# A change to a kernel

A Trainium2 kernel in raw Bass. Each change is traced through the code before it is run; then its result is given, and at the end why.

## The inputs

From the reference program:

~~~python
kernel_name = 'mk_gnn_preln_d4_gnn_r8_3bf275'
~~~

The reference program's inputs, by name, type and shape:

~~~text
x: float32 [6250, 64]
src: int32 [200000]
dst: int32 [200000]
edge_type_8: int32 [200000]
edge_weight: float32 [200000]
L0_gnn_w1: float32 [64, 64]
L0_gnn_b1: float32 [64]
L0_gnn_w2: float32 [64, 64]
L0_gnn_b2: float32 [64]
L1_gnn_W1: float32 [128, 64]
L1_gnn_b1: float32 [64]
L1_gnn_W2: float32 [64, 64]
L1_gnn_b2: float32 [64]
L2_gnn_W_self: float32 [64, 64]
L2_gnn_b_self: float32 [64]
L2_gnn_W_neigh: float32 [64, 64]
L2_gnn_b_neigh: float32 [64]
L3_gnn_basis1: float32 [4, 64, 64]
L3_gnn_comp1: float32 [8, 4]
L3_gnn_root1: float32 [64, 64]
L3_gnn_bias1: float32 [64]
L3_gnn_basis2: float32 [4, 64, 64]
L3_gnn_comp2: float32 [8, 4]
L3_gnn_root2: float32 [64, 64]
L3_gnn_bias2: float32 [64]
~~~

## The kernel

This version passes the check below. Parts that the changes do not touch are left out, as marked.

~~~python
import concourse.bass as bass
from concourse import mybir
from contextlib import ExitStack
N = 6250
E = 200000
D = 64
T = 8
NB = 4
P = 128
J = 50
NPAD = P * J
ST = 2
GH = 2
G = ST * GH
SH = P * GH
SC = ST * SH
K = 8
KD = 4
NI = -(-E // (SC * K))
NS = NI * K
EP = NS * SC
EH = EP // ST
NCH = NS * G
# ... lines 24 to 26 left out
HB = 16
HQ = 2
# ... lines 29 to 46 left out
MIDROW = (EH - SH * 2) * ST + (P - 1) * 2 * G + G + GH - 1
def gnn_kernel(nc, x, src, dst, typ, wgt, dst_row, prev_row, typ_row,
# ... lines 49 to 63 left out
    group_d = nc.dram_tensor("node_group_rows", [NS, P], f16).ap()
    sums_d = nc.dram_tensor("slot_sums", [NPAD + SLOTS, AW], f32).ap()
    with ExitStack() as ctx:
# ... lines 67 to 70 left out
        src_i = sb("src_i", [P, NCH + K * G], i32)
        srct_i = sb("srct_i", [P, NCH + K * G], i32)
# ... lines 73 to 105 left out
        grp = sb("node_groups", [P, NS])
        nodes = sb("nodes_in_groups", [P, NS])
        grp_id = sb("group_ids", [P, JA, P], f16)
        node_id = sb("node_ids", [P, JB])
        grows = sb("group_rows", [P, K, P], f16)
        picked = sb("picked_nodes", [P, D, JB])
        ident = sb("ident", [P, P])
# ... lines 113 to 119 left out
        pair = sb("pair", [P, ST])
# ... lines 121 to 130 left out
        idx = sb("idx", [P, K, G], i32)
        gat = sb("gat", [P, K, GH, ST, D])
        flags = sb("flags", [P, 2, KD, SH], bf16)
        keep = flags[:, 0, :, :]
        typb = flags[:, 1, :, :]
        keep8 = flags[:, :, :, :].rearrange("p r k n -> p (r k) n")
        dmp = sb("dmp", [P, KD, ST, GH, D])
        scn = sb("scn", [P, 2, SH])
        group_t = scn[:, :, :].rearrange("p b n -> p (b n)")[0:NS // 4, 0:2 * P].bitcast(f16)
        row_h = sb("row_half", [P, J])
        row_u = sb("row_edge", [P, J])
        row_q = sb("row_pair", [P, J])
        row_k = sb("row_superchunk", [P, J])
        cross = sb("cross", [P, J])
        mid = sb("mid", [P, D])
        share = sb("share", [P, JG, D])
        crow = [sb(f"crow{n}", [P, P]) for n in range(2)]
        oh = sb("oh", [P, 2, HB // HQ, P, HQ], f16)
        ol = sb("ol", [P, 2, HB // HQ, CW, HQ], f16)
        fst = sb("first_targets", [CP, CK])
        fst_k = sb("first_steps", [CP, CK])
        fst_g = sb("first_groups", [CP, HB])
        fst_u = sb("first_places", [CP, HB])
        chunk_n = sb("chunk_numbers", [CP, CK])
        step_n = sb("step_numbers", [P, NGRP])
        place_n = sb("place_in_window", [P, 1])
        mk, nx, sc_c, sc_w, sc_t = (sb(f"steps_{n}", [P, NGRP]) for n in ("marked", "next", "chunk", "window", "trash"))
        chunk_i = sb("chunk_index", [P, NGRP], i32)
        slot_i = sb("slot_index", [P, NGRP, 2], i32)
        keep_t = sb("keep_transposed", [NGRP, P], bf16)
        klm = sb("masked_sources", [P, CH])
        keys = sb("step_keys", [P, 3, P], f16)
        slr = sb("slot_rows", [P, 2, AW])
        slt = sb("slot_scans", [AW, 2, P])
        chk = gat[:, 0:2, :, :, :].rearrange("p k g t d -> p (k g t d)")
        cst = gat[:, :, :, :, :].rearrange("p (b x) g t d -> p b (x g t d)", b=2)
        srw = dmp[:, 0:2, :, :, :].rearrange("p k t g d -> p k (t g d)")[:, :, 0:AW]
        cuts = [KD * G * AW] + [2 * G * D] * 2 + [2 * SH] * 5
        shared = sb("shared", [P, max(sum(cuts), 2 * 5 * T * D)])
        at = [sum(cuts[:n]) for n in range(len(cuts))]
        axe = shared[:, 0:cuts[0]].rearrange("p (k t g d) -> p k t g d", k=KD, t=ST, g=GH)
        axf, axl = (shared[:, a:a + c].rearrange("p (b g t d) -> p b g t d", b=2, g=GH, t=ST)
                    for a, c in zip(at[1:3], cuts[1:3]))
        fil, fit, tpr, hsm, zed = (shared[:, a:a + c].rearrange("p (b n) -> p b n", b=2)
                              for a, c in zip(at[3:], cuts[3:]))
        ysl = shared[:, 0:2 * 5 * T * D].rearrange("p (b j n) -> p b j n", b=2, j=5)
        wprod = shared[:, 0:T * NB * D].rearrange("p (t b o) -> p t b o", t=T, b=NB)
        row_t = shared[:, 0:NCH]
        keep_r = shared[:, NCH:NCH + NCH // 2].bitcast(bf16)
# ... lines 180 to 186 stand in the diff
            return ps[:, 1024 * n:1024 * n + JG * D]
        s_edge = sem("edges_loaded")
        s_x = sem("x_loaded")
        s_row = sem("rows_loaded")
        s_w = sem("weights_loaded")
        s_const = sem("constants_made")
        s_zs = sem("zero_tiles_made")
        s_zero = sem("spread_table_zeroed")
        s_rowd = sem("flag_rows_written")
        s_flag = sem("flag_rows_made")
        s_v = sem("vector_chain")
        s_oh = sem("source_onehots_made")
        s_hist = sem("source_batches_counted")
        s_fst = sem("first_targets_loaded")
        s_split = sem("sources_split")
        s_fld = sem("edge_fields_made")
        s_foh = sem("first_onehots_made")
        s_fmk = sem("first_steps_marked")
        s_mkc = sem("marks_copied")
        s_stp = sem("steps_summed")
        s_val = sem("slot_rows_chosen")
        s_sel = sem("slot_rows_spread")
        s_tbl = sem("step_tables_made")
        s_kpt = sem("step_keeps_made")
        s_kpd = sem("step_keeps_written")
        s_kpl = sem("step_keeps_loaded")
        s_ctt = sem("chunk_fields_transposed")
        s_cte = sem("chunk_fields_kept")
        s_ctd = [sem(f"chunk_table_written{b}") for b in range(2)]
        s_x3 = sem("features_split")
        s_chk = sem("chunk_rows_gathered")
        s_klm = sem("sources_masked")
        s_kt = sem("step_keys_transposed")
        s_key = sem("step_keys_kept")
        s_soh = sem("step_onehots_made")
        s_stb = sem("step_banks_multiplied")
        s_acc = sem("step_banks_kept")
        s_blk = sem("blocks_multiplied")
        s_sum = sem("block_terms_summed")
# ... lines 226 to 251 left out
        s_gat = [sem(f"rows_gathered{k}") for k in range(K)]
        s_scl = sem("rows_scaled")
        s_turn = sem("rows_transposed")
        s_scan = sem("superchunks_scanned")
        s_back = sem("scans_transposed_back")
        s_evac = sem("scan_rows_evacuated")
        s_dump = [sem(f"scan_rows_dumped{h}") for h in range(KD // 2)]
        s_keep = [sem(f"keep_loaded{h}") for h in range(KD // 2)]
        s_axe = [sem(f"spread_rows_loaded{h}") for h in range(KD // 2)]
# ... lines 261 to 286 left out
        s_go_pe = sem("products_begun")
        s_fin = sem("result_ready")
        s_out = sem("result_written")
        MLP = 1
        PADDED = [s for s in range(NS - K, NS) if EH + s * SH >= E]
# ... lines 292 to 294 left out
        IDXF = NS + K
        def nth(q):
            return q - 1
# ... lines 298 to 330 left out
        def since(eng, semaphore, value):
            if not isinstance(value, int) or value > 0:
                eng.wait_ge(semaphore, value)
        def steps(eng, count, per, body, lag=0, tail=0):
# ... lines 335 to 337 left out
            with eng.Fori(PEEL, count - tail) as i:
                for k in range(per):
                    body(i * per + k, i, k, lambda n: True)
            for i in range(count - tail, count):
                for k in range(per):
                    body(per * i + k, i, k, lambda n: True)
            for k in range(lag):
                body(per * count + k, count, k, lambda n, k=k: n > k)
        def eights(eng, body, lag=0, tail=0):
            def unit(c, n, live):
                body(c * K + n, c, n, live)
            for n in range(K):
                unit(0, n, lambda m, n=n: n >= m)
            with eng.Fori(1, NI - tail) as c:
                for n in range(K):
                    unit(c, n, lambda m: True)
            for c in range(NI - tail, NI):
                for n in range(K):
                    unit(c, n, lambda m: True)
            for n in range(lag):
                unit(NI, n, lambda m, n=n: m > n)
        def lagged(c, n, lag):
            return (c if n >= lag else c - 1), (n - lag) % K
        def flags_loaded(q, h, i):
            return 32 * (nth(q) * NI + (NI if q > MLP else 0) + i)
# ... lines 363 to 374 left out
        def by_dma(q, n):
            return G - (n in BY_PRODUCT[q]), (GH - (n in BY_PRODUCT[q])) * (NS - K + n in PADDED)
        def gathered(q, s, c, n):
            done = sum(NI * by_dma(o, n)[0] - by_dma(o, n)[1] for o in range(1, q))
            per, left_out = by_dma(q, n)
            return 16 * (done + (c + 1) * per - left_out * is_at(s, NS - K + n))
# ... lines 381 to 383 left out
        def place(s, c, n, ahead):
            c1, n1 = c + (n + ahead) // K, (n + ahead) % K
            return s + ahead, c1, n1, not isinstance(s, int) or s + ahead < NS
        def product_bank(q, n):
            return bank(7 if q == MLP else 6 + n % 2, JB * D)
        def picked_until(q, c, n):
            if q == MLP:
                return products_until(q, c, n)
            return products_until(q, c, n - 1) if n else products_until(q, c, 0) - (K - 1 in BY_PRODUCT[q])
# ... lines 393 to 400 left out
        def _(sp):
# ... lines 402 to 427 left out
            for h in range(ST):
# ... lines 429 to 433 left out
            for t in range(ST):
                for a in range(4):
                    n = 4 * t + a
                    sp.wait_ge(s_cte, 2 * n + 2)
                    rows = ctab[(t * NS + a * (NS // 4)) * 2:(t * NS + (a + 1) * (NS // 4)) * 2, :]
                    sp.dma_start(rows.rearrange("(s u) n -> s (u n)", u=2), cst[0:NS // 4, n % 2, :]).then_inc(s_ctd[n % 2], 16)
# ... lines 440 to 457 left out
            def load_flags(s, h, n_rows, w):
                slots = keep8[:, KD * h:KD * h + KD, :] if n_rows == 1 else flags[:, :, 2 * h:2 * h + 2, :]
                for n in range(ST):
                    row = flags_d[0:n_rows, bass.ds(n * EH + s * SH, w * SH)][None, :, :].to_broadcast([D, n_rows, w * SH])
# ... lines 462 to 465 left out
                    sp.dma_start(to, row).then_inc(s_keep[h], 16)
# ... lines 467 to 470 left out
            def load_groups(c, h):
                rows = group_d[bass.ds(c * K + h * KD, KD), :].rearrange("k e -> (k e)")[None, :].to_broadcast([P, KD * P])
                sp.dma_start(grows[:, KD * h:KD * h + KD, :].rearrange("p k e -> p (k e)"), rows).then_inc(s_grl[h], 16)
            def edge_pass(q):
                if BY_PRODUCT[q]:
                    sp.wait_ge(s_grd, 16)
                    since(sp, s_msk, products_until(q, 0, 0))
# ... lines 478 to 481 left out
                for h in range(2):
# ... lines 483 to 485 left out
                    else:
                        load_flags(KD * h, h, 1, KD)
                def within(s):
                    return not isinstance(s, int) or s < NS
                def step(s, c, n, live):
                    if q != MLP and n % KD == 0 and live(KD) and within(s + KD):
                        sp.wait_ge(s_scan, nth(q) * NS + s)
                        load_flags(s + KD, 1 - n // KD, 1, KD)
                    if q == MLP and n % 2 == 0 and within(s + KD):
                        sp.wait_ge(s_axc, s + 2)
                        load_spread(s + KD, n // 2 % 2)
                    if q == MLP and n % 2 and within(s - 1 + KD):
                        sp.wait_ge(s_scan, nth(q) * NS + s + 1)
                        load_flags(s - 1 + KD, n // 2 % 2, 2, 2)
                    if BY_PRODUCT[q] and n % KD == KD - 1 and (not isinstance(c, int) or c + 1 < NI):
                        since(sp, s_msk, products_until(q, c, n + 1))
                        load_groups(c + 1, n // KD)
                eights(sp, step, 0, 1)
# ... lines 504 to 518 left out
            for h in range(KD // 2):
                sp.wait_ge(s_keep[h], flags_loaded(NPASS, h, 0))
            sp.wait_ge(s_out, 16 * NG)
        @block.gpsimd
        def _(pool):
# ... lines 524 to 535 left out
            nc.gpsimd.memset(ident[:, :], 0.0)
            nc.gpsimd.memset(lower[:, :], 0.0).then_inc(s_const, 1)
            pool.wait_ge(s_const, 1)
            nc.gpsimd.affine_select(out=ident[:, :], in_=ident[:, :], compare_op=ALU.not_equal, fill=1.0,
# ... lines 540 to 551 left out
            for n in range(ST):
# ... lines 553 to 595 left out
            for b in range(2):
                pool.wait_ge(s_ctd[b], 16 * 2 * ST)
# ... lines 598 to 606 left out
            def edge_pass(q):
# ... lines 608 to 613 left out
                def step(s, c, k, live):
                    pool.wait_ge(s_idx, nth(q) * IDXF + s + 1)
                    since(pool, s_turn, nth(q) * NS + s - (K - 1))
                    pool.sem_inc(s_go_pool, 1)
                    for g in range(G):
                        if any(is_at(s, unit) for unit in PADDED) and g % ST == ST - 1:
                            continue
                        if k in BY_PRODUCT[q] and g == G - 1:
                            continue
                        nc.gpsimd.indirect_dma_start(gat[:, k, g // ST, g % ST, :], None, table[:, :],
                                                     bass.IndirectOffsetOnAxis(ap=idx[:, k, g:g + 1], axis=0)
                                                     ).then_inc(s_gat[k], 16)
                eights(pool, step, tail=1)
                for h in range(KD // 2):
# ... lines 628 to 643 left out
        def _(act):
# ... lines 645 to 651 left out
            roots = [0]
            def root(c=slice(0, J)):
                roots[0] += 1
                act.wait_ge(s_sq, roots[0])
                nc.scalar.activation(st[1][:, c], st[0][:, c], ACT.Sqrt).then_inc(s_rt, 1)
            def keep_transposed(name, g):
                c = ORDER_T.index((name, g))
                act.wait_ge(s_lt, c + 1)
                since(act, s_lm, features_used(c))
                nc.scalar.copy(tsl[:, c % 2, :], wide(c % 2)).then_inc(s_lc, 1)
            def typed(m, g, some=range(JG)):
                for j in range(g * JG + some[0], g * JG + some[-1] + 1):
                    act.wait_ge(s_ym, m * J + j + 1)
                    y = j // 5
                    since(act, s_yd[y % 2], 16 * (m * NG + y // 2))
                    nc.scalar.copy(ysl[:, y % 2, j % 5, :], bank(4 + j % 2)).then_inc(s_ya, 1)
            def group(g):
                return slice(g * JG, g * JG + JG)
            def edge_pass(q):
                lag = 3 if q == MLP else 1
                def step(s, c, n, live):
                    b, k = n % 2, n % KD
                    if q == MLP and live(0):
                        act.wait_ge(s_axe[k // 2], 16 * (c * 2 + n // KD + 1))
                        since(act, s_turn, nth(q) * NS + s - 1)
                        for to, first in ((axf, 0), (axl, T)):
                            last = nc.scalar.copy(to[:, b, :, :, :].rearrange("p g t d -> p t g d"),
                                                  axe[:, k, :, :, first:first + D])
                        last.then_inc(s_axc, 1)
                    if q == MLP and live(2):
                        act.wait_ge(s_mlp, s - 1)
                        act.wait_ge(s_wsum, s - 1)
                        since(act, s_scan, nth(q) * NS + s - 3)
                        nc.scalar.activation(zed[:, b, :], bank(6, SH), ACT.Relu,
                                             bias=eb2[:, 0:1]).then_inc(s_zed, 1)
                        nc.scalar.copy(inv_s[:, bass.ds((s - 2) * G, G)], bank(6)[:, SH:SH + G]).then_inc(s_wev, 1)
                    if q == MLP and live(1):
                        act.wait_ge(s_hsum, s)
                        nc.scalar.activation(hsm[:, 1 - b, :], hsm[:, 1 - b, :], ACT.Relu).then_inc(s_relu, 1)
                    if live(lag):
                        c1, n1 = lagged(c, n, lag)
                        k1 = n1 % KD
# ... lines 694 to 700 stand in the diff
                            act.dma_start(scans[bass.ds((s - lag - 1) * SC, 2 * SC), :].rearrange("(p r) d -> p (r d)", p=P),
                                          dmp[:, k1 - 1:k1 + 1, :, :, :].rearrange("p k t g d -> p (k t g d)")
                                          ).then_inc(s_dump[k1 // 2], 16)
                eights(act, step, lag)
            root()
            for n in range(4 * ST):
                for g in range(GH):
                    m = GH * n + g
                    act.wait_ge(s_ctt, m + 1)
                    since(act, s_ctd[n % 2], 16 * (n // 2))
                    nc.scalar.copy(cst[0:NS // 4, n % 2, :].rearrange("s (u f g e) -> s u f g e", u=2, f=NF, g=GH)[:, :, :, g, :],
                                   bank(4 + m % 4)[0:NS // 4, :].rearrange("s (f u e) -> s u f e", u=2, f=NF)
                                   ).then_inc(s_cte, 1)
            act.wait_ge(s_grt, 1)
            nc.scalar.copy(group_t, bank(1)[0:NS // 4, :]).then_inc(s_grk, 1)
            root()
            act.wait_ge(s_rowd, 32)
            def keep_keys(g, h, live):
                act.wait_ge(s_kt, g + 1)
                if live:
                    act.wait_ge(s_soh, 8 * g + 4 * h - 4)
                nc.scalar.copy(keys[:, :, h * BS:h * BS + BS],
                               bank(6, 3 * P).rearrange("p (f u) -> p f u", f=3)[:, :, h * BS:h * BS + BS]).then_inc(s_key, 1)
            def keep_slot_rows(b, h, live):
                act.wait_ge(s_bbk, b + 1)
                if live is not None:
                    act.wait_ge(s_slot[h], 16 * live)
                nc.scalar.copy(srw[:, h, :], bank(7, AW)).then_inc(s_srw, 1)
            keep_keys(0, 0, False)
            def group_of_steps(g, live, more):
                for n in range(8):
                    h = n // 4
                    for r in range(4):
                        act.wait_ge(s_stb, 32 * g + 4 * n + r + 1)
                        if n % 4 == 0 and r == 0 and live(1):
                            act.wait_ge(s_blk, 2 * g + h - 1)
                        i0 = n % 4 * HB + 4 * r
                        nc.scalar.copy(acc[h].rearrange("p j (s i) -> p j s i", s=WN)[:, :, :, i0:i0 + 4],
                                       bank(r, 4 * CW).rearrange("p (u j s) -> p j s u", u=4, s=WN)).then_inc(s_acc, 1)
# ... lines 740 to 792 left out
        def _(dve):
            v = nc.vector
            chained, roots = [0], [0]
            def link(ins):
                chained[0] += 1
                ins.then_inc(s_v, 1)
                dve.wait_ge(s_v, chained[0])
# ... lines 800 to 846 left out
            last_chunks = fa.rearrange("p (s g) -> p s g", g=G)[:, :, G - 1]
# ... lines 848 to 861 left out
            def step_onehots(ahead):
# ... lines 863 to 870 left out
                onehots(oh[0:CP, b, :, :, :], iota_hi[0:CP, :, :], fst_u[:, :])
# ... lines 872 to 909 left out
            def count_sources(s, i, k, live):
                b = k % 2
                since(dve, s_hist, s - 1)
                onehots(oh[:, b, :, :, :], iota_hi[:, :, :], hi_s[:, bass.ds(s * HB, HB)])
# ... lines 914 to 926 left out
            dve.wait_ge(s_ctt, GH * 4 * ST)
# ... lines 928 to 933 left out
            def fill_index(q):
                v.tensor_copy(idx[:, :, :].rearrange("p k g -> p (k g)"), idx_tab[q][:, 0:K * G]).then_inc(s_idx, K)
# ... lines 936 to 938 left out
            for n in range(ST):
# ... lines 940 to 954 left out
            def mask_sources(g):
                dve.wait_ge(s_chk, 16 * (g + 1))
                since(dve, s_kt, g)
# ... lines 958 to 979 left out
            def group_of_steps(g, live, more):
                for n in range(8):
# ... lines 982 to 986 left out
                    for to, ids, f in ((oh[:, b, :, :, :], iota_hi[:, :, :], 0),
# ... lines 988 to 1001 left out
            dense(dve, group_of_steps, last_blocks)
            def split_table(q):
                rows = ws if q == MLP else hs
                since(dve, s_tab, 16 * NG * min(q, 2))
                def by_group(a):
                    return a[:, :, :].rearrange("p (a b) d -> p a d b", b=JB)
                for n in range(3):
                    last = v.tensor_copy(x3p[:, n, :, :, :], by_group(rows))
                    if n < 2:
                        link(last)
                        link(v.tensor_tensor(by_group(hs), by_group(rows), x3p[:, n, :, :, :], ALU.subtract))
                        rows = hs
                last.then_inc(s_x3p, 1)
            def mask_groups(q, s, c, n):
                if n not in BY_PRODUCT[q]:
                    return
                h = n // KD
                dve.wait_ge(s_grl[h], 16 * (product_loads(q) + c + 1))
                since(dve, s_pgt, products_until(q, c, n - 1) if n else products_until(q, c, 0) - (K - 1 in BY_PRODUCT[q]))
                v.tensor_tensor(masks[:, n % 2, :, :], grows[:, n, :].unsqueeze(1).to_broadcast([P, JA, P]),
                                grp_id[:, :, :], ALU.is_equal).then_inc(s_msk, 1)
            def pick_nodes(q, s, c, n):
                if n not in BY_PRODUCT[q]:
                    return
                dve.wait_ge(s_pgt, products_until(q, c, n + 1))
                since(dve, s_turn, nth(q) * NS + s - (K - 1))
                since(dve, s_pick, products_until(q, c, n))
                v.scalar_tensor_tensor(out=picked[:, :, :], in0=node_id[:, :].unsqueeze(1).to_broadcast([P, D, JB]),
                                       scalar=nodes[:, bass.ds(s, 1)],
                                       in1=product_bank(q, n).rearrange("p (d b) -> p d b", b=JB),
                                       op0=ALU.is_equal, op1=ALU.mult).then_inc(s_chosen, 1)
                dve.wait_ge(s_chosen, products_until(q, c, n + 1))
                v.tensor_reduce(out=gat[:, n, GH - 1, ST - 1, :], in_=picked[:, :, :], axis=AX.X,
                                op=ALU.add).then_inc(s_pick, 1)
            def edge_pass(q):
                scale = wgt_tab[q]
                if BY_PRODUCT[q]:
                    split_table(q)
                    for s in range(3):
# ... lines 1041 to 1047 stand in the diff
                    link(v.tensor_copy(fit[:, 1, SH - 1:SH], ps[:, 512 * 6 + 1:512 * 6 + 2]))
                def step(s, c, n, live):
                    b = n % 2
                    if live(0):
                        dve.wait_ge(s_gat[n], gathered(q, s, c, n))
                        v.tensor_copy(idx[:, n, :], idx_tab[q][:, bass.ds((s + K) * G, G)]).then_inc(s_idx, 1)
                        if n in BY_PRODUCT[q] and scale is not None:
                            dve.wait_ge(s_pick, products_until(q, c, n + 1))
                        if scale is not None:
                            rows4 = gat[:, n, :, :, :].rearrange("p g t d -> p (g t) d")
                            v.tensor_tensor(rows4, rows4,
                                            scale[:, bass.ds(s * G, G)].unsqueeze(2).to_broadcast([P, G, D]),
                                            ALU.mult).then_inc(s_scl, 1)
                    if q == MLP and live(0):
                        s1, c1, n1, there = place(s, c, n, 1)
                        if there:
                            pick_nodes(q, s1, c1, n1)
                        dve.wait_ge(s_turn, nth(q) * NS + s + 1)
                        dve.wait_ge(s_keep[n // 2 % 2], flags_loaded(q, n // 2 % 2, c * 2 + n // KD + 1))
                        since(dve, s_fil, s)
                        v.tensor_tensor_scan(fil[:, b, :], keep[:, n % KD, :], bank(4 + b, SH),
                                             fil[:, 1 - b, SH - 1:SH], ALU.mult, ALU.add)
                        v.tensor_tensor_scan(fit[:, b, :], keep[:, n % KD, :], bank(4 + b)[:, SH:2 * SH],
                                             fit[:, 1 - b, SH - 1:SH], ALU.mult, ALU.add).then_inc(s_fil, 1)
                        dve.wait_ge(s_fil, s + 1)
                        since(dve, s_mlp, s - 1)
                        v.tensor_tensor(hsm[:, b, :], bank(b, SH), fil[:, b, :], ALU.add).then_inc(s_hsum, 1)
                        since(dve, s_wsum, s - 1)
# ... lines 1076 to 1082 stand in the diff
                            values, kept, op = zed[:, 1 - b, :], keep[:, n1 % KD, :], ALU.max
                        else:
                            dve.wait_ge(s_turn, nth(q) * NS + s)
                            dve.wait_ge(s_keep[n1 // KD], flags_loaded(q, n1 // KD, c1 + 1))
                            values, kept, op = bank(1 - b, SH), keep8[:, n1, :], ALU.add
                        since(dve, s_scan, nth(q) * NS + s - 1)
                        since(dve, s_back, nth(q) * NS + s - 2)
                        v.tensor_tensor_scan(scn[:, 1 - b, :], kept, values,
                                             scn[:, b, SH - 1:SH], ALU.mult, op).then_inc(s_scan, 1)
                    if live(0):
                        for ahead, work in ((1, pick_nodes), (3, mask_groups)):
# ... lines 1094 to 1100 stand in the diff
            v.tensor_tensor_scan(csum[:, :], ones[:, :], deg[:, :], 0.0, ALU.mult, ALU.add).then_inc(s_tot, 1)
            link(v.tensor_scalar(dmask[:, :], deg[:, :], 1.0, None, ALU.min))
            dve.wait_ge(s_pre, 1)
            link(v.tensor_copy(pre[:, :], bank(6, 1)))
            link(v.tensor_scalar(csum[:, :], csum[:, :], pre[:, 0:1], None, ALU.add))
            def whole(result, scale, step):
                link(v.tensor_scalar(result, result, scale, -(step - 1) / (2.0 * step), ALU.mult, ALU.add))
                link(v.tensor_scalar(result, result, ROUND, None, ALU.add))
                link(v.tensor_scalar(result, result, ROUND, None, ALU.subtract))
            def row_of(result, e):
                link(v.tensor_scalar(row_h[:, :], e, float(EH), None, ALU.is_ge))
                link(v.scalar_tensor_tensor(out=row_u[:, :], in0=row_h[:, :], scalar=-float(EH), in1=e,
                                            op0=ALU.mult, op1=ALU.add))
                link(v.tensor_copy(row_q[:, :], row_u[:, :]))
                whole(row_q[:, :], 1.0 / (2 * SH), 2 * SH)
                link(v.scalar_tensor_tensor(out=row_u[:, :], in0=row_q[:, :], scalar=-2.0 * SH, in1=row_u[:, :],
                                            op0=ALU.mult, op1=ALU.add))
                link(v.tensor_scalar(row_k[:, :], row_u[:, :], float(SH), None, ALU.is_ge))
                link(v.scalar_tensor_tensor(out=row_u[:, :], in0=row_k[:, :], scalar=-float(SH), in1=row_u[:, :],
                                            op0=ALU.mult, op1=ALU.add))
                link(v.scalar_tensor_tensor(out=row_h[:, :], in0=row_h[:, :], scalar=float(GH), in1=row_u[:, :],
                                            op0=ALU.mult, op1=ALU.add))
                link(v.scalar_tensor_tensor(out=row_h[:, :], in0=row_k[:, :], scalar=float(G), in1=row_h[:, :],
                                            op0=ALU.mult, op1=ALU.add))
                link(v.scalar_tensor_tensor(out=row_h[:, :], in0=row_q[:, :], scalar=2.0 * SC, in1=row_h[:, :],
                                            op0=ALU.mult, op1=ALU.add))
                whole(row_u[:, :], 1.0 / GH, GH)
                return v.scalar_tensor_tensor(out=result, in0=row_u[:, :], scalar=float(2 * G - GH), in1=row_h[:, :],
                                              op0=ALU.mult, op1=ALU.add)
            link(v.tensor_scalar(st[2][:, :], csum[:, :], -1.0, 0.0, ALU.add, ALU.max))
            row_of(end_i[:, :], st[2][:, :]).then_inc(s_endi, 1)
            link(v.tensor_tensor(st[2][:, :], csum[:, :], deg[:, :], ALU.subtract))
            link(row_of(st[2][:, :], st[2][:, :]))
            link(v.tensor_tensor(st[2][:, :], st[2][:, :], nid[:, :], ALU.subtract))
            link(v.tensor_tensor(st[2][:, :], st[2][:, :], dmask[:, :], ALU.mult))
            link(v.tensor_tensor(start_i[:, :], st[2][:, :], nid[:, :], ALU.add))
            link(v.tensor_tensor(cross[:, :], csum[:, :], deg[:, :], ALU.subtract))
            link(v.tensor_scalar(cross[:, :], cross[:, :], float(EH), None, ALU.is_lt))
            link(v.scalar_tensor_tensor(out=cross[:, :], in0=csum[:, :], scalar=float(EH), in1=cross[:, :],
# ... lines 1140 to 1148 left out
            for t in range(NG + 2):
# ... lines 1150 to 1161 left out
                if 0 <= t - 2 < NG:
# ... lines 1163 to 1165 left out
                    dve.sem_inc(s_sprd, 1)
                    dve.sem_inc(s_tabrdy, 1)
# ... lines 1168 to 1186 left out
            dve.sem_inc(s_lin, NG)
# ... lines 1188 to 1205 left out
            dve.sem_inc(s_lin, NG)
# ... lines 1207 to 1216 left out
            dve.sem_inc(s_lin, NG)
# ... lines 1218 to 1226 left out
        def _(pe):
            pe.wait_ge(s_const, 2)
            for ahead in range(2):
                pe.wait_ge(s_foh, ahead + 1)
                for c in range(CK):
                    last = nc.tensor.matmul(bank(1)[:, ahead * P:ahead * P + NGRP], oh[0:CP, ahead, c // HQ, :, c % HQ],
# ... lines 1233 to 1238 left out
            nc.tensor.transpose(bank(2)[0:NGRP, 2 * P:3 * P], mk[:, :], ident[:, :]).then_inc(s_stp, 1)
            pe.wait_ge(s_val, 1)
            for h in range(2):
                for n in range(WN):
                    last = nc.tensor.matmul(bank(3)[n * BS:n * BS + BS, h * NGRP:h * NGRP + NGRP],
                                            ident[:, h * BS:h * BS + BS], sc_t[:, :], start=True, stop=True)
            last.then_inc(s_sel, 1)
            def count_sources(s, i, k, live):
                b = k % 2
                pe.wait_ge(s_oh, s + 1)
                for c in range(HB):
                    last = nc.tensor.matmul(bank(0, J), oh[:, b, c // HQ, :, c % HQ], ol[:, b, c // HQ, 0:J, c % HQ],
# ... lines 1251 to 1253 left out
            steps(pe, NHB // 2, 2, count_sources, tail=1)
            pe.wait_ge(s_grp, 1)
            for a in range(4):
                last = nc.tensor.transpose(bank(1)[0:NS // 4, a * P:a * P + P], grp[:, a * (NS // 4):(a + 1) * (NS // 4)],
                                           ident[:, :])
            last.then_inc(s_grt, 1)
            pe.wait_ge(s_fld, 1)
            for n in range(4 * ST):
                t, a = n // 4, n % 4
                for g in range(GH):
                    m = GH * n + g
                    since(pe, s_cte, m - 3)
                    for f, rows in enumerate((f_win, f_src, f_col, f_typ)):
                        last = nc.tensor.transpose(bank(4 + m % 4)[0:NS // 4, f * P:f * P + P],
                                                   rows.rearrange("p (s g t) -> p g t s", g=GH, t=ST)
                                                   [:, g, t, a * (NS // 4):(a + 1) * (NS // 4)], ident[:, :])
                    last.then_inc(s_ctt, 1)
            def turn_keys(g, live):
# ... lines 1272 to 1274 left out
                for f, rows in enumerate((klm[:, :], chk[:, 2 * CH:3 * CH], chk[:, 3 * CH:4 * CH])):
                    last = nc.tensor.transpose(bank(6)[:, f * P:f * P + P], rows, ident[:, :])
# ... lines 1277 to 1290 left out
            def turn_sums(b, h):
                pe.wait_ge(s_sum, b + 1)
                nc.tensor.transpose(bank(4 + h)[0:AW, 2 * P:3 * P], slr[:, h, :], ident[:, :]).then_inc(s_fwd, 1)
            def turn_scans(b, h, live):
# ... lines 1295 to 1297 left out
                nc.tensor.transpose(bank(7, AW), slt[:, h, :],
                                    ident[0:AW, 0:AW]).then_inc(s_bbk, 1)
            turn_keys(0, False)
            pe.wait_ge(s_x3, 1)
            def group_of_steps(g, live, more):
                for n in range(8):
                    h, b = n // 4, n % 2
                    pe.wait_ge(s_soh, 8 * g + n + 1)
                    for r in range(4):
                        if live(1) or n > 0:
                            pe.wait_ge(s_acc, 32 * g + 4 * n + r - 3)
                        for c in range(4 * r, 4 * r + 4):
                            last = nc.tensor.matmul(bank(r)[:, c % 4 * CW:c % 4 * CW + CW], oh[:, b, c // HQ, :, c % HQ],
# ... lines 1311 to 1331 left out
            def turn(name, g, rows):
# ... lines 1333 to 1338 left out
                since(pe, s_lc, c - 1)
                for q in range(JG // 2):
                    last = nc.tensor.transpose(wide(c % 2)[:, q * P:q * P + P],
                                               rows[:, g * JG + 2 * q:g * JG + 2 * q + 2, :].rearrange("p j d -> p (j d)"),
                                               ident[:, :])
                last.then_inc(s_lt, 1)
            def multiply(name, g, features=None):
# ... lines 1346 to 1348 left out
                since(pe, s_le, slot_read(key))
# ... lines 1350 to 1356 left out
                    if g + 1 < NG:
                        turn(name, g + 1, rows)
                    multiply(name, g)
            def typed(m, g):
                c = ORDER_T.index((f"y{m}", g))
                pe.wait_ge(s_lc, c + 1)
                for j in range(g * JG, g * JG + JG):
                    since(pe, s_ya, m * J + j - 1)
                    q = (j - g * JG) // 2
                    last = nc.tensor.matmul(bank(4 + j % 2), tsl[:, c % 2, q * P:q * P + P],
                                            wz[m][:, j % 2, :], start=True, stop=True)
                    last.then_inc(s_ym, 1)
                pe.wait_ge(s_ym, m * J + g * JG + JG)
                pe.sem_inc(s_lm, 1)
            def edge_pass(q):
                mlp = q == MLP
                lag = 2 if mlp else 1
                scaled = sum(w is not None for w in wgt_tab[:q])
                def by_edge(a, g):
                    return a.rearrange("d (p g) -> d g p", g=GH)[:, g, :]
                def multiply_rows(s, c, n, groups=range(JA)):
                    if n not in BY_PRODUCT[q]:
                        return
                    if groups[0] == 0:
                        pe.wait_ge(s_msk, products_until(q, c, n + 1))
                        since(pe, s_pick, picked_until(q, c, n))
                    for a in groups:
                        for t in range(3):
                            last = nc.tensor.matmul(product_bank(q, n), masks[:, n % 2, a, :],
                                                    x3p[:, t, a, :, :].rearrange("p d b -> p (d b)"),
                                                    start=a == 0 and t == 0, stop=a == JA - 1 and t == 2)
                    if groups[-1] == JA - 1:
                        last.then_inc(s_pgt, 1)
                def multiply_some(s, c, k, live, groups):
                    s1, c1, n1, there = place(s, c, k, 2)
                    if live(0) and there:
                        multiply_rows(s1, c1, n1, groups)
                if BY_PRODUCT[q]:
# ... lines 1395 to 1400 stand in the diff
                        if wgt_tab[q] is not None:
                            pe.wait_ge(s_scl, scaled * NS + s + 1)
                        else:
                            pe.wait_ge(s_gat[k], gathered(q, s, c, k))
                            if k in BY_PRODUCT[q]:
                                pe.wait_ge(s_pick, products_until(q, c, k + 1))
                        if mlp:
                            since(pe, s_hsum, s - 1)
                        else:
                            since(pe, s_scan, nth(q) * NS + s - 1)
                        pe.sem_inc(s_go_pe, 1)
                        for g in range(GH):
                            last = nc.tensor.transpose(by_edge(bank(b, SH), g),
                                                       gat[:, k, g, :, :].rearrange("p t d -> p (t d)"), ident[:, :])
                        if mlp:
                            pe.wait_ge(s_axc, s + 1)
                            since(pe, s_tpr, s - 1)
                            pe.sem_inc(s_go_pe, 1)
                            for to, rows in ((bank(4 + b, SH), axf), (bank(4 + b)[:, SH:2 * SH], axl)):
                                for g in range(GH):
                                    last = nc.tensor.transpose(by_edge(to, g), rows[:, b, g, :, :].rearrange("p t d -> p (t d)"),
                                                               ident[:, :])
                        last.then_inc(s_turn, 1)
                    multiply_some(s, c, k, live, range(0, 4 if mlp else 5))
                    if mlp and live(1):
                        pe.wait_ge(s_relu, s)
                        since(pe, s_wev, s - 1)
                        pe.sem_inc(s_go_pe, 1)
                        nc.tensor.matmul(bank(6, SH), bd["w2"][:, :], hsm[:, 1 - b, :],
                                         start=True, stop=True).then_inc(s_mlp, 1)
                        pe.wait_ge(s_tpr, s)
                        for g in range(GH):
                            last = nc.tensor.matmul(bank(6)[:, SH + ST * g:SH + ST * g + ST], by_edge(tpr[:, 1 - b, :], g),
                                                    pair[:, :], start=True, stop=True)
                        last.then_inc(s_wsum, 1)
                    if mlp:
                        multiply_some(s, c, k, live, range(4, 7))
                    if live(lag):
                        b1 = (k - lag) % 2
                        pe.wait_ge(s_scan, nth(q) * NS + s - lag + 1)
                        since(pe, s_evac, nth(q) * NS + s - lag - 1)
                        pe.sem_inc(s_go_pe, 1)
                        for g in range(GH):
                            last = nc.tensor.transpose(bank(2 + b1)[:, g * P:g * P + P],
# ... lines 1445 to 1451 stand in the diff
                if t < NG:
                    turn("g1", t, ws)
                if 0 <= t - 1 < NG:
                    turn("g2", t - 1, hs)
                if t < NG:
                    multiply("g1", t)
                if 0 <= t - 2 < NG:
                    turn("ab", t - 2, hs)
                if 0 <= t - 1 < NG:
                    multiply("g2", t - 1)
                if 0 <= t - 2 < NG:
                    multiply("ea", t - 2, "ab")
                    multiply("eb", t - 2, "ab")
            pe.wait_ge(s_le, plain_until("eb"))
            pe.wait_ge(s_cross, 1)
            for n in range(2):
                last = nc.tensor.matmul(ps[:, 512 * 6 + n:512 * 6 + n + 1], crow[n][:, :], ones[:, 0:1],
                                        start=True, stop=True)
            last.then_inc(s_crs, 1)
            edge_pass(1)
            products("sf", hs)
            pe.wait_ge(s_le, plain_until("sf"))
            edge_pass(2)
            for t in range(NG + 1):
                if t > 0:
                    turn("y0", t - 1, hs)
                if t < NG:
                    turn("ng", t, ws)
                    multiply("ng", t)
                if t > 0:
                    typed(0, t - 1)
            products("r1", hs)
            pe.wait_ge(s_le, plain_until("r1"))
            pe.wait_ge(s_ya, J)
            edge_pass(3)
            for g in range(NG):
                turn("y1", g, hs)
                typed(1, g)
            products("r2", hs)
# ... lines 1491 to 1493 left out
def kernel(**inputs):
# ... lines 1495 to 1501 left out
    def by_superchunk(row):
        return _np.ascontiguousarray(row.reshape(ST, NS, P, GH).transpose(2, 1, 3, 0).reshape(P, NCH))
# ... lines 1504 to 1506 left out
    before = _np.concatenate([_np.full(1, -1, dst.dtype), dst[:-1]])
# ... lines 1508 to 1528 left out
~~~

## The check

Each version is built for the chip and then run in the instruction-level simulator with its race detector on. The run must end, and the outputs must be finite and agree with the reference within bounds. A version can fail by a data race, a semaphore race, a deadlock, NaN or inf, wrong values, a read of memory that it has not written, or a refusal by the build. The simulator fills memory that was never written with NaN and refuses most reads of bytes that still belong to an earlier tile.

## Change 1, to the kernel above

~~~diff
--- before.py
+++ after.py
@@ -180,7 +180,12 @@
         typ_r = shared[:, 2 * NCH:2 * NCH + NCH // 2].bitcast(bf16)
         acc = [a.bitcast(bf16).rearrange("p (j n) -> p j n", j=J + T)
                for a in (shared[:, 0:aw], big[:, x3w:x3w + aw])]
+        scr = oh[:, :, :, :, :].rearrange("p b q w i -> p (b q w i)").bitcast(f32).rearrange("p (n e) -> p n e", n=K)
         ps = ctx.enter_context(nc.psum_tensor("ps", [P, 8 * 512], f32))
+        def turned(n):
+            return ps[:, SH * n:SH * n + SH]
+        def turned_back(n):
+            return ps[:, SH * (K + n):SH * (K + n) + SH]
         def bank(n, w=512):
             return ps[:, 512 * n:512 * n + w]
         def wide(n):
@@ -694,7 +699,8 @@
                         act.wait_ge(s_back, nth(q) * NS + s - lag + 1)
                         since(act, s_dump[k1 // 2], 16 * (nth(q) * NI * 2 + c1 * 2 + n1 // KD))
                         nc.scalar.copy(dmp[:, k1, :, :, :],
-                                       bank(2 + k1 % 2, G * D).rearrange("p (g t d) -> p t g d", g=GH, t=ST)
+                                       (turned_back(n1) if q > 2 else bank(2 + k1 % 2, G * D)
+                                        ).rearrange("p (g t d) -> p t g d", g=GH, t=ST)
                                        ).then_inc(s_evac, 1)
                         if k1 % 2:
                             act.wait_ge(s_evac, nth(q) * NS + s - lag + 1)
@@ -1041,7 +1047,7 @@
                         mask_groups(q, s, 0, s)
                         if s == 0:
                             pick_nodes(q, 0, 0, 0)
-                link(v.memset(scn[:, 1, SH - 1:SH], 0.0))
+                link(v.memset((scr[:, K - 1, :] if q > 2 else scn[:, 1, :])[:, SH - 1:SH], 0.0))
                 if q == MLP:
                     dve.wait_ge(s_crs, 1)
                     v.tensor_copy(fil[:, 1, SH - 1:SH], bank(6, 1))
@@ -1076,7 +1082,15 @@
                         v.scalar_tensor_tensor(out=tpr[:, b, :], in0=typb[:, n % KD, :], scalar=typc[:, 0:1],
                                                in1=fit[:, b, :], op0=ALU.is_equal, op1=ALU.mult
                                                ).then_inc(s_tpr, 1)
-                    if live(1):
+                    if q > 2 and live(KD):
+                        c1, n1 = lagged(c, n, KD)
+                        dve.wait_ge(s_turn, nth(q) * NS + s - KD + 1)
+                        dve.wait_ge(s_keep[n1 // KD], flags_loaded(q, n1 // KD, c1 + 1))
+                        since(dve, s_scan, nth(q) * NS + s - KD)
+                        since(dve, s_back, nth(q) * NS + s - KD - K + 1)
+                        v.tensor_tensor_scan(scr[:, n1, :], keep8[:, n1, :], turned(n1),
+                                             scr[:, (n1 - 1) % K, SH - 1:SH], ALU.mult, ALU.add).then_inc(s_scan, 1)
+                    if q <= 2 and live(1):
                         c1, n1 = lagged(c, n, 1)
                         if q == MLP:
                             dve.wait_ge(s_zed, s)
@@ -1094,7 +1108,7 @@
                             s1, c1, n1, there = place(s, c, n, ahead)
                             if there and not (q == MLP and ahead == 1):
                                 work(q, s1, c1, n1)
-                eights(dve, step, 1, tail=1)
+                eights(dve, step, KD if q > 2 else 1, tail=1)
             dve.wait_ge(s_ax, 16)
             link(v.tensor_copy(cnt[:, :, :], ax[:, :, D:AW]))
             link(v.tensor_reduce(out=deg[:, :], in_=cnt[:, :, :], axis=AX.X, op=ALU.add))
@@ -1395,6 +1409,28 @@
                     pe.wait_ge(s_x3p, sum(len(BY_PRODUCT[o]) > 0 for o in range(1, q + 1)))
                     for s in range(2):
                         multiply_rows(s, 0, s)
+                def step_of_four(s, c, k, live):
+                    if k % KD != KD - 1:
+                        return
+                    if live(0):
+                        pe.wait_ge(s_scl, scaled * NS + s + 1)
+                        since(pe, s_scan, nth(q) * NS + s - (K - 1))
+                        pe.sem_inc(s_go_pe, 1)
+                        for n in range(k - KD + 1, k + 1):
+                            for g in range(GH):
+                                last = nc.tensor.transpose(by_edge(turned(n), g),
+                                                           gat[:, n, g, :, :].rearrange("p t d -> p (t d)"), ident[:, :])
+                            last.then_inc(s_turn, 1)
+                    if live(KD):
+                        pe.wait_ge(s_scan, nth(q) * NS + s - KD + 1)
+                        since(pe, s_evac, nth(q) * NS + s - KD - (K - 1))
+                        pe.sem_inc(s_go_pe, 1)
+                        for m in range(KD):
+                            n = (k + 1 + m) % K
+                            for g in range(GH):
+                                last = nc.tensor.transpose(turned_back(n)[:, g * P:g * P + P], by_edge(scr[:, n, :], g),
+                                                           ident[:, :])
+                            last.then_inc(s_back, 1)
                 def step(s, c, k, live):
                     b = k % 2
                     if live(0):
@@ -1445,7 +1481,10 @@
                                                        by_edge(scn[:, b1, :], g), ident[:, :])
                         last.then_inc(s_back, 1)
                     multiply_some(s, c, k, live, range(7 if mlp else 5, JA))
-                eights(pe, step, lag, tail=1)
+                if q > 2:
+                    eights(pe, step_of_four, KD, tail=1)
+                else:
+                    eights(pe, step, lag, tail=1)
             pe.wait_ge(s_tot, 1)
             nc.tensor.matmul(bank(6, 1), lower[:, :], csum[:, J - 1:J], start=True, stop=True).then_inc(s_pre, 1)
             for t in range(NG + 2):
~~~

### Trace

**Step 1. The hunks.**
- Hunk 1 adds `scr`, an f32 view of `oh`, plus `turned(n)` and `turned_back(n)`, which are windows of `ps`.
- Hunk 2 makes the ACT evacuation read `turned_back(n1)` for q > 2.
- Hunk 3 moves the zero seed to `scr[:, K-1, SH-1]`.
- Hunk 4 makes the DVE scan lag KD=4 units for q > 2. It reads `turned(n1)`, writes `scr[:, n1]`, and uses s_turn, s_keep, s_scan and s_back.
- Hunk 5 sets the DVE lag to 4.
- Hunk 6 adds PE `step_of_four`, which does four units per visit and uses s_scl, s_scan, s_evac, s_turn and s_back.
- Hunk 7 selects it for q > 2. In the printed calls this is only `edge_pass(3)`.

**Step 2. Shapes and banks.** `oh` is [P,2,8,128,2] f16, so 4096 f16 or 2048 f32 per partition. K*SH = 8*256 = 2048, so the view fits exactly. `turned(n)` covers columns 256n to 256n+255, so n=0,1 lie in bank 0, 2,3 in bank 1, 4,5 in bank 2 and 6,7 in bank 3. `turned_back(n)` starts at column 2048+256n, so n=0,1 lie in bank 4 and n=6,7 in bank 7. Each transpose stays inside one bank. All operands are f32 in SBUF going to PSUM from PE, which is legal.

**Step 3. Does the DVE lag count right?** At c=0, n=4, `live(KD)` is true, and `lagged` gives c1=0, n1=0. The wait is s_turn ≥ base+1. The scan initial is `scr[:, 7, SH-1:SH]`, seeded by the memset through `link`. In a middle trip, s=8c+5 gives n1=1 and unit 8c+1, with initial slot 0. The wait s_scan ≥ base+s-4 makes the previous scan complete. In the epilogue, n=0..3 with c=NI gives `4 > n` true, n1=4..7 and c1=NI-1. The scans total NS, so the count holds.

**Step 4. Is a `scr` slot overwritten too early?** The slot of unit u=s-4 was last used by unit s-12. `since(dve, s_back, ... s - KD - K + 1)` asks for s-11 units turned back, which includes unit s-12. Closed by that wait.

**Step 5. PE group trips.** The first visit is s=3. It waits for four scalings, writes slots 0..3, and `live(4)` is false. At s=7 it writes slots 4..7, then waits s_scan ≥ base+4 and turns back (7+1+m)%8 = 0..3. At s=8c+3 it waits s_scan ≥ base+8c-4, which covers units up to 8c-5, the previous users of slots 0..3. The back part waits for base+8c and turns slots 4..7. In the epilogue only n=3 acts: `live(0)` is false, s_scan is base+NS, and slots 4..7 are turned. s_turn and s_back each rise by NS.

**Step 6. Is there a deadlock?** PE at 8c+3 needs the scale of unit 8c+3. DVE issues it at step 8c+3, before its scan of unit 8c-1. That scan needs the turns of visit 8c-1, which are already issued. Its s_back demand is 8c-8, met by visit 8c-5. At DVE step 8c+7 the demand is 8c-4, met by the back half of visit 8c-1. Pool waits for the turn of unit s-8, from an earlier visit. SP loads flags after s_scan reaches s, and the scan of unit 8c+4 comes only at DVE step 8c+8. No cycle is seen in the printed waits.

**Step 7. Evacuation slots.** ACT keeps lag 1 in its own loop. It waits s_back ≥ base+s and then copies unit s-1 from `turned_back(n1)` with n1=(n-1)%8, which is the right slot. Before overwriting, PE waits s_evac ≥ base+s-11, covering unit s-12, the last of the four former users. At the level of bytes this closes.

**Step 8. Does it also close per bank?** The Trainium skill, in "PSUM — Partial Sum Buffer", says that two engines may not access one bank and quadrant at once, even at disjoint columns, and that reads beside TensorE writes count. Old code gave units alternate banks, `bank(b, SH)` and `bank(2 + b1)`. Now two units share each bank, and the increment sits inside the unit loop:
`last.then_inc(s_back, 1)` under `for m in range(KD)`.
At the first back visit, s=7:
- PE writes slot 0, columns 2048..2303 of bank 4, and s_back becomes base+1.
- PE goes straight on to slot 1, columns 2304..2559, also bank 4, with no wait between them.
- ACT at s=1 waits `s_back, nth(q)*NS + s - lag + 1` = base+1, and its s_dump wait concerns only `dmp`. It then reads `turned_back(0)` in bank 4.

Nothing makes ACT wait for base+2, and nothing makes PE wait for the evacuation of slot 0 before writing slot 1. The s_evac wait stands before the whole group and covers only units eight back. ACT's read and PE's write to bank 4 in the same quadrants are therefore unordered.

**Step 9. Does the same hold in the turned half?** PE posts s_turn after slot 0 of bank 0 and then writes slot 1 of bank 0. DVE at s=4 waits for only base+1, then s_keep, an s_scan of base+0 and an old s_back, and scans `turned(0)`. The scale of unit 4 before it needs only its gather and does not order it behind the turn of unit 1. This is a second unordered pair. Between groups the ordering is sound: at s=8c+7 PE writes banks 2,3 while DVE may read banks 0,1.

**Step 10. Could another wait order ACT by accident?** On ACT's first trip of pass 3, the diff context shows s_back and s_dump directly before the copy. s_dump for earlier passes is already met. ACT is idle until s_back rises, so it starts reading just as PE is writing the second unit. `pe.sem_inc(s_go_pe, 1)` comes before the group, so it gives no completion edge. The MLP path shows the care now missing: before reading the first half of bank 6, ACT waits for both s_mlp and s_wsum, the second writer of that bank.

**Step 11. The remaining places.** The values of `BY_PRODUCT[3]` and `wgt_tab[3]` are left out. The new PE step issues no row products, which needs an empty `BY_PRODUCT[3]` and a scaled pass; this cannot be decided here. On entry to pass 3, PE waits for s_le and s_ya, so the banks are drained. On exit, the final s_scan wait covers banks 0 to 3. `typed` writes banks 4 and 5 after s_lc, which ACT posts after its evacuations in its strict FIFO. The other users of `oh` among the printed lines finish before the passes.

**Step 12. Weighing.** Counts, slots and values look right. The fault met is the PSUM bank shared by two units that are signalled one at a time. It recurs in every group of pass 3, in PE against DVE first and PE against ACT next. No schedule-independent edge removes it. The forecast is a bank conflict reported as a data race. The residual chance of a pass lies in a detector that compares only bytes.

Verdict before the run: it fails with a data race (chance of passing: 17 in 100).

### Result

The version failed with a data race.

~~~text
PsumBankConflict: PSUM bank conflict (core 0): DVE READ(ps) and the earlier PE WRITE(ps) both use PSUM bank 0, partitions 0-31, and nothing orders them: the earlier instruction is PE instruction #30726 and engine DVE is only synchronized with PE instructions through #30724.
Prior Instruction I-12770 :  PE Matmult out=[dt.float32@ps_set+257:[[4096, 128], [2, 128]]] in=[dt.float32@ident_set:[[128, 128], [1, 128]], dt.float32@gat_set+384:[[2048, 128], [1, 128]]] start_tensor_calc=True stop_tensor_calc=True is_transpose=True tile_size=(128, 128) tile_position=(0, 0)  update:S[rows_transposed]++1
Current Instruction I-7550 : DVE TensorScalarPtr wait:S[scans_transposed_back]>=777 out=[dt.float32@oh_set:[[2048, 128], [1, 256]]] in=[dt.bfloat16@flags_set:[[2048, 128], [1, 256]], dt.float32@oh_set+2047:[[2048, 128], [1, 1]], dt.float32@ps_set:[[4096, 128], [1, 256]]] op0=AluOpType.mult reverse0=False op1=AluOpType.add reverse1=False apply_transpose=False is_tensor_scalar_addr=False is_scalar_tensor_tensor=True is_tensor_tensor_scan=True negate_second_output=False  update:S[superchunks_scanned]++1
~~~

## Trying a fix

Step 9 found this pair. DVE's scan of unit 0, whose wait 777 is 784 + 4 - 11, reads `turned(0)`; PE #30726 writes `turned(1)` at `ps_set+257`, beyond #30724, the last ordered one. Step 8's ACT twin shares the cure: post only once the group's banks are written.

~~~diff
--- before.py
+++ after.py
@@ -1421,5 +1421,5 @@
                                 last = nc.tensor.transpose(by_edge(turned(n), g),
                                                            gat[:, n, g, :, :].rearrange("p t d -> p (t d)"), ident[:, :])
-                            last.then_inc(s_turn, 1)
+                        last.then_inc(s_turn, KD)
                     if live(KD):
                         pe.wait_ge(s_scan, nth(q) * NS + s - KD + 1)
@@ -1431,5 +1431,5 @@
                                 last = nc.tensor.transpose(turned_back(n)[:, g * P:g * P + P], by_edge(scr[:, n, :], g),
                                                            ident[:, :])
-                            last.then_inc(s_back, 1)
+                        last.then_inc(s_back, KD)
                 def step(s, c, k, live):
                     b = k % 2
~~~

Each group of four fills two whole banks, and one increment of KD now follows its last transpose, so DVE and ACT start behind every PE write there. Totals stay NS per pass. PE's waits for s_scan and s_evac cover both banks before reuse, and no printed consumer needs part of a group early, so no cycle appears. The left-out `BY_PRODUCT[3]`, other users of `oh` and the pass borders remain the risk. Chance of passing: 82 in 100.

The patched version passed the check.

The pass confirms that one increment of `KD` after a group's last transpose orders both reported engines' accesses and, by the same reasoning, ACT's; neither hunk was tested alone, and the patched version was not run on a chip. The fault is cured with more order than needed: a bank is complete after two units, so the overlap of reading a group's first bank while PE writes its second is given up. No further printed place needs mending.

## Why change 1 failed

The rule comes from the Trainium skill's page on PSUM: two engines may not be in one bank and quadrant at once, even at disjoint columns. Before the change, consecutive units used alternate banks, and PE posted a unit only after its last transpose into that bank. On trn2 an overlap raises `PSUM_COLLISION` and can spoil the read, so the result on a chip could be wrong too.

The trace in hindsight. The forecast of a failure was right. Step 9 decided it with the reported pair. Step 8 found the matching PE and ACT pair in bank 4, which the message does not show and which the second hunk of the patched version orders. Step 10 guessed at timing when it called ACT idle, and nothing rests on it. Step 11 left `BY_PRODUCT[3]` and `wgt_tab[3]` open; the pass of the patched version, which keeps `step_of_four`, shows that they fit in the simulator and supports the counts of steps 3 to 7. The doubt in step 12 about a detector that compares only bytes is settled: it checks banks.

To carry over. When PSUM windows shrink so that two units share a bank, and the producer signals per unit while writing on, check that each consumer waits for the last write into the quadrants of that bank that it reads, and not only for its own columns, or that the producer waits for the read before it writes there again.
